# ViT tower with attention, routed mixture of experts and token mixing

A Trainium2 kernel in raw Bass, and a series of changes to it. Each change is traced through the code, then its result is given.

Five engine programs run side by side and are ordered by named semaphores that the producing instructions raise. Float32 operands are split into a high half written by act and a low half written by dve or pool, and `three` on pe sums three partial products. After attention and routing, while the shared expert runs, dve writes the largest expert load to `count_i`; pool, act, dve and pe each load it and branch. The `If` arms run seven experts over up to `SLOTS` gathered tokens, and the `Else` arms run them over all tokens with `dense_expert`; both add into banks 4 to 7. The gathered operands `xg_h` and `xg_l` lie in the first `G` = 512 columns of `xh` and `xl`, which hold the normalised tokens as two blocks of `NT` = 640 columns.

## The inputs

The reference program's inputs, by name, type and shape:

~~~text
x: float32 [16, 3, 96, 96]
L0_tok_W_lin: float32 [256, 768]
L0_tok_b_lin: float32 [256]
L0_tok_class_token: float32 [1, 1, 256]
L0_tok_position_embeddings: float32 [1, 37, 256]
L0_attn_w_q: float32 [256, 1024]
L0_attn_w_k: float32 [256, 1024]
L0_attn_w_v: float32 [256, 1024]
L0_attn_w_o: float32 [1024, 256]
L0_attn_rel_bias_table: float32 [32, 16]
L0_ffn_router_w: float32 [7, 256]
L0_ffn_w_gate: float32 [7, 256, 1024]
L0_ffn_w_up: float32 [7, 256, 1024]
L0_ffn_w_down: float32 [7, 1024, 256]
L0_ffn_sw_gate: float32 [1, 256, 1024]
L0_ffn_sw_up: float32 [1, 256, 1024]
L0_ffn_sw_down: float32 [1, 1024, 256]
L1_attn_W_delta: float32 [256, 256]
L1_attn_b_delta: float32 [256]
L1_attn_W_value: float32 [256, 256]
L1_attn_b_value: float32 [256]
L1_ffn_W_r: float32 [256, 256]
L1_ffn_W_k: float32 [256, 256]
L1_ffn_W_v: float32 [256, 256]
L1_ffn_mu_r: float32 [256]
L1_ffn_mu_k: float32 [256]
~~~

## The kernel

This version passes the check below. Parts that the changes do not touch are left out, as marked.

~~~python
import math
from contextlib import ExitStack
import numpy as np
import concourse.bass as bass
from concourse import mybir
F32 = mybir.dt.float32
F32R = mybir.dt.float32r
ACT = mybir.ActivationFunctionType
ALU = mybir.AluOpType
AX = mybir.AxisListType
P = 128
B = 16
PATCH = 16
GRID = 96 // PATCH
NP = GRID * GRID
T = NP + 1
N = B * T
D = 256
KD = D // P
FP = 3 * PATCH * PATCH
KF = FP // P
HEADS = 16
DH = 64
INNER = HEADS * DH
HP = INNER // P
HID = 1024
KH = HID // P
E = 7
NX = E + 1
C = 2
NC = N // C
BC = B // C
NPC = BC * NP
PAIRS = B // 2
PPC = PAIRS // C
NT = 640
TT = NT // P
T2 = 2 * T
SC = 2 * PPC * T2
MASK = -1e30
SLOTS = 256
ST = SLOTS // P
W1 = KD * HID
BUCKETS = 32
EPS = 1e-5
MC = [(0, 0), (1, 0), (0, 1), (1, 1)]
PB_POS, PB_CLS, PB_BLIN, PB_BD, PB_BV, PB_MUR, PB_MUK, PB_WR = 0, 74, 76, 78, 80, 82, 84, 86
PB = PB_WR + KD * E
CB_ID, CB_TRI, CB_OH = 0, P, P + E * E
CB = CB_OH + 100
RB_IOTA, RB_PART, RB_TRI, RB_ONES = 0, SLOTS, SLOTS + ST, SLOTS + ST + P
RB_REAL = RB_ONES + P
RB = RB_REAL + TT
def pat(a, off, *dims):
    return bass.AP(a.tensor, a.offset + off, [list(a.ap[0])] + [list(d) for d in dims])
def vit_tower(nc, patches, w_lin, par, const, table, w_q, w_k, w_v, w_o, w_gate, w_up, w_down, w_l1, rconst, out):
    ctx = ExitStack()
    with ctx:
        def sb(name, cols, dt=F32):
            return ctx.enter_context(nc.sbuf_tensor(name, [P, cols], dt))
        def sem(name):
            return ctx.enter_context(nc.semaphore(name))
# ... lines 63 to 87 left out
        ps = ctx.enter_context(nc.psum_tensor("ps", [P, 8, 512], F32))
        PW = KF * NPC * C
# ... lines 90 to 94 left out
        HR = 4 * NC
# ... lines 96 to 107 left out
        G = KD * SLOTS
# ... lines 109 to 112 left out
        XW = B * (T + 1)
# ... lines 114 to 125 left out
        bias_q = ptb[:, 0:HEADS * T]
        cbe = ptb[:, 0:N]
        ident = cb[:, CB_ID:CB_ID + P]
        XT = [(0, 4, 7, 0), (4, 7, 6, P), (7, 10, 7, 0)]
        assert XT[-1][1] == TT * KD
        LG0, POS0, CNT0 = 0, 48, 96
        count_i = ctx.enter_context(nc.sbuf_tensor("count_i", [P, 1], mybir.dt.int32))
        s = {n: sem(n) for n in (
            "d_par d_const d_table d_wlin d_l1 d_out "
            "const_set pad_set mask_set bias_mm bias_ev d_bias tok_hi tok_lo tok_mm cls_set h_ready "
            "ln_mean ln_xc ln_sq ln_var ln_std ln_rs ln_xn ln_hi ln_lo "
            "v_mm v_ev_act v_ev_dve q_mm k_mm q_ev k_ev sc_mm sc_ev maxed shifted expd summed recip normed "
            "pt_mm pt_ev ctx_mm ctx_hi ctx_lo wo_mm "
            "d_rc xt_mm xt_hi xt_lo sel_set pos_mm count_set "
            "g_mm g_silu g_mul g_hi g_lo g_row g_pt g_pg g_gath g_xh g_xl g_y g_yh g_yl g_chain "
            "rt_mm rt_shift rt_exp dve_chain comb_set cb_mm cb_ev up_lo gu_mm silu_ok gate_mul "
            "weighted cbe_set hid_hi hid_lo dn_mm moe_mm l1_hi l1_lo ra_mm ra_sig scan_chain "
            "mix_mul mix_ok mix_hi mix_lo mixk_lo rk_mm r_sig k_relu k_sq k_hi k_lo vv_mm out_ok").split()}
        d_patch = [sem(f"d_patch{i}") for i in range(3)]
        d_w = [sem(f"d_w{i}") for i in range(3)]
        w_hi = [sem(f"w_hi{i}") for i in range(3)]
        w_lo = [sem(f"w_lo{i}") for i in range(3)]
        WBASE = (1, 1, 2)
        def bank(k, cols=512, off=0):
            return ps[:, k, off:off + cols]
        def chunk(a, c, width=N):
            return pat(a, c * NC, [width, KD], [1, NC])
        block = ctx.enter_context(nc.Block())
        @block.sync
        def _(sp):
            sp.dma_start(wlin_s, w_lin).then_inc(s["d_wlin"], 16)
# ... lines 157 to 162 left out
            def part(p):
                return ws[:, p * W1:(p + 1) * W1]
            def rows(w, k):
                return w.rearrange("(k p) n -> p k n", p=P)
# ... lines 167 to 176 left out
            with sp.Fori(0, NX) as e:
                for p, w in ((0, w_gate), (1, w_up), (2, w_down)):
                    k = KD if p < 2 else KH
                    sp.wait_ge(w_lo[p], e + WBASE[p])
                    if p == 1:
                        sp.wait_ge(s["up_lo"], e + 1)
                    sp.dma_start(part(p).rearrange("p (k n) -> p k n", k=k),
                                 w[bass.ds(e, 1)].rearrange("o (k p) n -> p (o k) n", p=P)).then_inc(d_w[p], 16)
# ... lines 185 to 190 left out
        def _(pool):
# ... lines 192 to 198 left out
            def up_low(e):
                r = slice(W1 + W1 // 2, 2 * W1)
                pool.wait_ge(w_hi[1], e + 2)
                g.tensor_tensor(wl[:, r], ws[:, r], wh[:, r].bitcast(F32), ALU.subtract).then_inc(s["up_lo"], 1)
            def down_low(e):
                r = slice(2 * W1, 3 * W1)
                pool.wait_ge(w_hi[2], e + (WBASE[2] + 1))
                g.tensor_tensor(wl[:, r], ws[:, r], wh[:, r].bitcast(F32), ALU.subtract).then_inc(w_lo[2], 1)
            up_low(-1)
            for t in range(2 * HP + 1):
                if t < 2 * HP:
                    pool.wait_ge(s["maxed"], t + 1)
                    sc = pat(sreg[0:T2, :], (t % 3) * SC, [T2, 8], [1, T2])
                    g.tensor_tensor(sc, sc, pat(stat[0:T2, :], (t % 3) * 24, [1, 8], [0, T2]),
                                    ALU.subtract).then_inc(s["shifted"], 1)
                if t >= 1:
                    u = t - 1
                    pool.wait_ge(s["recip"], u + 1)
                    sc = pat(sreg[0:T2, :], (u % 3) * SC, [T2, 8], [1, T2])
                    g.tensor_tensor(sc, sc, pat(stat[0:T2, :], (u % 3) * 24 + 16, [1, 8], [0, T2]),
                                    ALU.mult).then_inc(s["normed"], 1)
            up_low(0)
            down_low(0)
            pool.wait_ge(s["count_set"], 1)
            with pool.If(pool.value_load(count_i[0:1, 0:1]) <= SLOTS):
                up_low(1)
                down_low(1)
                with pool.Fori(1, E) as e:
                    up_low(e + 1)
                    down_low(e + 1)
            with pool.Else():
                def dense_expert(e):
                    def weigh(u):
                        pool.wait_ge(s["gate_mul"], e * 16 + (u + 1))
                        pool.wait_ge(s["hid_lo"], e * 16 + (u - 1))
                        g.tensor_tensor(wprod_b[:, (u % 2) * NC:(u % 2 + 1) * NC],
                                        prod_b[:, (u % 2) * NC:(u % 2 + 1) * NC],
                                        cbe[:, (u // 8) * NC:(u // 8 + 1) * NC], ALU.mult).then_inc(s["weighted"], 1)
                    def low(u):
                        pool.wait_ge(s["hid_hi"], e * 16 + (u + 1))
                        g.tensor_tensor(hid_l[:, (u % 4) * NC:(u % 4 + 1) * NC],
                                        wprod_b[:, (u % 2) * NC:(u % 2 + 1) * NC],
                                        hid_h[:, (u % 4) * NC:(u % 4 + 1) * NC].bitcast(F32),
                                        ALU.subtract).then_inc(s["hid_lo"], 1)
                    weigh(0)
                    for u in range(1, 16):
                        weigh(u)
                        low(u - 1)
                    low(15)
                for i in range(2):
                    g.memset(wprod_b[:, i * NC:(i + 1) * NC], 0.0).then_inc(s["weighted"], 1)
                pool.wait_ge(s["cb_ev"], 2 * E)
                pool.wait_ge(s["weighted"], 2)
                with pool.Fori(1, NX) as e:
                    up_low(e)
                    g.tensor_copy(cbe, cbc[:, bass.ds((e - 1) * N, N)]).then_inc(s["cbe_set"], 1)
                    pool.wait_ge(s["cbe_set"], e)
                    dense_expert(e)
            for i in range(2, 5):
                r = slice(i * KD * D, (i + 1) * KD * D)
                pool.wait_ge(s["l1_hi"], i + 1)
                g.tensor_tensor(l1_l[:, r], l1_s[:, r], l1_h[:, r].bitcast(F32), ALU.subtract).then_inc(s["l1_lo"], 1)
            for c in range(C):
                pool.wait_ge(s["mix_hi"], 2 * c + 2)
                g.tensor_tensor(chunk(xk_l, c), chunk(tmp[3], c), chunk(xk_h, c).bitcast(F32),
                                ALU.subtract).then_inc(s["mixk_lo"], 1)
        @block.scalar
        def _(act):
            a = nc.scalar
            def w_high(p, n):
                a.activation(wh[:, p * W1:p * W1 + n], ws[:, p * W1:p * W1 + n], ACT.Copy).then_inc(w_hi[p], 1)
            act.wait_ge(s["d_wlin"], 16)
            a.activation(wh[:, 0:KF * D], wlin_s, ACT.Copy).then_inc(s["tok_hi"], 1)
            for i in range(3):
                n = PW // 3
                act.wait_ge(d_patch[i], 16)
                a.activation(patch_h[:, i * n:(i + 1) * n], patch_s[:, i * n:(i + 1) * n],
                             ACT.Copy).then_inc(s["tok_hi"], 1)
            act.wait_ge(d_w[2], 16)
            w_high(2, W1)
            def preload(func, j):
                a.activation(small[:, 8 + j:9 + j], eps[:, 0:1], func)
            def square(L, c):
                act.wait_ge(s["ln_xc"], 2 * L + c + 1)
                a.activation(chunk(sq[:], c), chunk(xc[:], c), ACT.Square).then_inc(s["ln_sq"], 1)
            def root(L, c):
                act.wait_ge(s["ln_var"], 2 * L + c + 1)
                a.activation(rstd[:, c * NC:(c + 1) * NC], bank(4 + 2 * c, NC), ACT.Sqrt,
                             bias=eps[:, 0:1]).then_inc(s["ln_std"], 1)
            def high(L, c):
                act.wait_ge(s["ln_xn"], 2 * L + c + 1)
                a.activation(chunk(xh[:], c, NT), chunk(xnf[:], c, NT), ACT.Copy).then_inc(s["ln_hi"], 1)
            def norm(L):
                square(L, 0)
# ... lines 293 to 304 left out
            for i in range(0, 2 * PAIRS, 2):
                act.wait_ge(s["v_mm"], i + 1)
                a.activation(v_all[0:T2, i * 512:(i + 1) * 512], ps[0:T2, i % 4, :], ACT.Copy).then_inc(s["v_ev_act"], 1)
                if i in (0, 2):
                    act.wait_ge(d_w[i // 2], 16)
# ... lines 310 to 314 left out
            def q_evac(n):
                hp, c = n // 2, n % 2
                act.wait_ge(s["q_mm"], n + 1)
                if hp >= 2:
                    act.wait_ge(s["sc_mm"], 2 * hp - 2)
                a.activation(qb[:, (hp % 2) * NT + c * NC:(hp % 2) * NT + (c + 1) * NC], bank(6, NC),
                             ACT.Copy).then_inc(s["q_ev"], 1)
            def k_evac(n):
                hp, c = n // 2, n % 2
                act.wait_ge(s["k_mm"], n + 1)
                if hp >= 2:
                    act.wait_ge(s["sc_mm"], 2 * hp - 2)
                a.activation(kb[:, (hp % 2) * N + c * NC:(hp % 2) * N + (c + 1) * NC], bank(7, NC),
                             ACT.Copy).then_inc(s["k_ev"], 1)
            for n in range(2):
                q_evac(n)
                k_evac(n)
            for t in range(2 * HP + 2):
                if t >= 2:
# ... lines 334 to 337 left out
                    a.activation(pat(ptb[0:T2, :], (v % 2) * SC, [SC // 2, 2], [1, SC // 2]),
                                 pat(ps[0:T2, 2, :], 0, [512, 2], [1, SC // 2]), ACT.Copy).then_inc(s["pt_ev"], 1)
                if t + 2 < 2 * HP:
                    q_evac(t + 2)
# ... lines 342 to 346 left out
                if t >= 2:
                    act.wait_ge(s["ctx_mm"], v + 1)
                    hp, c = v // 2, v % 2
                    a.activation(ctx_h[:, hp * N + c * NC:hp * N + (c + 1) * NC], bank(4 + v % 2, NC),
                                 ACT.Copy).then_inc(s["ctx_hi"], 1)
            act.dma_start(rcb, rconst).then_inc(s["d_rc"], 16)
            act.dma_start(l1_s, w_l1).then_inc(s["d_l1"], 16)
            def expert_high(p, e):
                act.wait_ge(d_w[p], e * 16 + 16 * (WBASE[p] + 1))
                w_high(p, W1)
# ... lines 357 to 366 left out
            high(1, 1)
            a.activation(ident_r, ident, ACT.Copy).then_inc(s["xt_hi"], 1)
            def silu(e, u):
                act.wait_ge(s["gu_mm"], e * 16 + (u + 1))
                if not (isinstance(e, int) and e == 0 and u < 2):
                    act.wait_ge(s["gate_mul"], e * 16 + (u - 1))
                a.activation(silu_b[:, (u % 2) * NC:(u % 2 + 1) * NC], bank(2 * (u % 2), NC),
                             ACT.Silu).then_inc(s["silu_ok"], 1)
            def shared_high(u):
                act.wait_ge(s["gate_mul"], u + 1)
                if u >= 4:
                    act.wait_ge(s["dn_mm"], u - 3)
                a.activation(hid_h[:, (u % 4) * NC:(u % 4 + 1) * NC], prod_b[:, (u % 2) * NC:(u % 2 + 1) * NC],
                             ACT.Copy).then_inc(s["hid_hi"], 1)
            def tokens_high(i):
                n0, n1, b, o = XT[i]
                act.wait_ge(s["xt_mm"], i + 1)
                a.activation(xt_h[:, n0 * P:n1 * P], bank(b, (n1 - n0) * P, o), ACT.Copy).then_inc(s["xt_hi"], 1)
            for u in range(16):
                silu(0, u)
                if u >= 1:
                    shared_high(u - 1)
                if u == 2:
                    act.wait_ge(s["rt_shift"], 1)
                    a.activation(route[:, 80:115], route[:, 80:115], ACT.Exp).then_inc(s["rt_exp"], 1)
                if 3 <= u < 6:
                    tokens_high(u - 3)
# ... lines 394 to 396 left out
            act.wait_ge(s["g_gath"], 1)
            a.activation(xg_h, bank(0), ACT.Copy).then_inc(s["g_xh"], 1)
            act.wait_ge(s["dn_mm"], 16)
            expert_high(2, 1)
            def dense_expert(e):
                def high(u):
                    act.wait_ge(s["weighted"], e * 16 + (u - 13))
                    act.wait_ge(s["dn_mm"], e * 16 + (u - 3))
                    a.activation(hid_h[:, (u % 4) * NC:(u % 4 + 1) * NC], wprod_b[:, (u % 2) * NC:(u % 2 + 1) * NC],
                                 ACT.Copy).then_inc(s["hid_hi"], 1)
                silu(e, 0)
                for u in range(1, 16):
                    silu(e, u)
                    high(u - 1)
                high(15)
            act.wait_ge(s["count_set"], 1)
            with act.If(act.value_load(count_i[0:1, 0:1]) <= SLOTS):
                def gathered_expert(e, final):
                    x = e - 1
                    def silu(i):
                        act.wait_ge(s["g_mm"], x * 4 + (i + 1))
                        b = 2 if i == 2 else 0
                        a.activation(pat(silu_g, (i % 2) * G, [SLOTS, 2], [1, SLOTS]),
                                     pat(bank(b), 0, [512, 2], [1, SLOTS]), ACT.Silu).then_inc(s["g_silu"], 1)
                    def high(i):
                        act.wait_ge(s["g_mul"], x * 4 + (i + 1))
                        a.activation(gh_h[:, i * G:(i + 1) * G], prod_g[:, (i % 2) * G:(i % 2 + 1) * G],
                                     ACT.Copy).then_inc(s["g_hi"], 1)
                    for i in range(3):
                        silu(i)
                        high(i)
                    silu(3)
                    if not final:
                        expert_high(0, e + 1)
                    high(3)
                    if not final:
                        expert_high(1, e + 1)
                        act.wait_ge(s["g_gath"], x + 2)
                        a.activation(xg_h, bank(0), ACT.Copy).then_inc(s["g_xh"], 1)
                    act.wait_ge(s["g_y"], x + 1)
                    act.wait_ge(s["g_pt"], x + 1)
                    for st in range(ST):
                        a.activation(y_h[:, st * D:(st + 1) * D], bank(2 + st, D), ACT.Copy,
                                     scale=cw_slot[:, st:st + 1]).then_inc(s["g_yh"], 1)
                    if not final:
                        expert_high(2, e + 1)
                gathered_expert(1, False)
                with act.Fori(2, E) as e:
                    gathered_expert(e, False)
                gathered_expert(E, True)
            with act.Else():
                dense_expert(1)
                with act.Fori(2, NX) as e:
                    act.wait_ge(s["gate_mul"], e * 16)
                    expert_high(0, e)
                    expert_high(1, e)
                    act.wait_ge(s["dn_mm"], e * 16)
                    expert_high(2, e)
                    dense_expert(e)
            preload(ACT.Sqrt, 3)
            act.wait_ge(s["d_l1"], 16)
            act.wait_ge(s["moe_mm"], 1)
            for i in range(5):
                r = slice(i * KD * D, (i + 1) * KD * D)
                a.activation(l1_h[:, r], l1_s[:, r], ACT.Copy).then_inc(s["l1_hi"], 1)
            norm(2)
            for i, (m, c) in enumerate(MC):
# ... lines 464 to 466 left out
            def previous(c):
                act.wait_ge(s["ln_xn"], 8 + 2 * c)
                for k in range(2):
                    for m in range(KD):
                        j = 2 * k + m
                        a.activation(pat(tmp[(4, 1)[k]], m * N + c * NC, [T, BC], [1, T]),
                                     pat(xnf[:], m * XW + c * BC * (T + 1), [T + 1, BC], [1, T]),
                                     ACT.Copy, scale=small[:, 4 + j:5 + j]).then_inc(s["mix_mul"], 1)
            def mix_high(c):
                for k in range(2):
                    act.wait_ge(s["mix_ok"], 4 * c + 2 * k + 2)
                    a.activation(chunk((xh[:, 0:KD * N], xk_h)[k], c), chunk(tmp[2 + k], c),
                                 ACT.Copy).then_inc(s["mix_hi"], 1)
            preload(ACT.Sqrt, 5)
            square(3, 0)
# ... lines 482 to 490 left out
            for i, (m, c) in enumerate(MC):
# ... lines 492 to 494 left out
                if m == KD - 1:
# ... lines 496 to 498 left out
                    act.wait_ge(s["k_sq"], c + 1)
                    a.activation(chunk(xh[:], c), chunk(tmp[4], c), ACT.Copy).then_inc(s["k_hi"], 1)
        @block.vector
        def _(dve):
            v = nc.vector
            chain = [0]
            def link(ins):
                chain[0] += 1
                ins.then_inc(s["dve_chain"], 1)
                dve.wait_ge(s["dve_chain"], chain[0])
            def sub(o, x, hi):
                return v.tensor_tensor(o, x, hi.bitcast(F32), ALU.subtract)
            def w_low(p, n):
                return sub(wl[:, p * W1:p * W1 + n], ws[:, p * W1:p * W1 + n],
                           wh[:, p * W1:p * W1 + n]).then_inc(w_lo[p], 1)
            dve.wait_ge(s["tok_hi"], 1)
            sub(wl[:, 0:KF * D], wlin_s, wh[:, 0:KF * D]).then_inc(s["tok_lo"], 1)
            for i in range(3):
                n = PW // 3
                dve.wait_ge(s["tok_hi"], i + 2)
                r = slice(i * n, (i + 1) * n)
                sub(patch_l[:, r], patch_s[:, r], patch_h[:, r]).then_inc(s["tok_lo"], 1)
            dve.wait_ge(s["bias_mm"], 1)
            v.tensor_copy(pat(bias_q[0:T, :], 0, [T, HEADS], [1, 32]),
# ... lines 523 to 539 left out
            def centre(L, c):
                dve.wait_ge(s["ln_mean"], 2 * L + c + 1)
                v.tensor_tensor(chunk(xc[:], c), chunk(hT[:], c), pat(bank(2 * c), 0, [0, KD], [1, NC]),
                                ALU.subtract).then_inc(s["ln_xc"], 1)
            def invert(L, c):
                r = rstd[:, c * NC:(c + 1) * NC]
                dve.wait_ge(s["ln_std"], 2 * L + c + 1)
                v.reciprocal(r, r).then_inc(s["ln_rs"], 1)
                dve.wait_ge(s["ln_rs"], 2 * L + c + 1)
            def normal(L, c):
                invert(L, c)
                v.tensor_tensor(chunk(xnf[:], c, NT), chunk(xc[:], c), pat(rstd[:], c * NC, [0, KD], [1, NC]),
                                ALU.mult).then_inc(s["ln_xn"], 1)
            def low(L, c):
                dve.wait_ge(s["ln_hi"], 2 * L + c + 1)
                sub(chunk(xl[:], c, NT), chunk(xnf[:], c, NT), chunk(xh[:], c, NT)).then_inc(s["ln_lo"], 1)
            def norm_rest(L):
                for c in range(C):
                    normal(L, c)
                    low(L, c)
            def norm(L):
                centre(L, 0)
                centre(L, 1)
                norm_rest(L)
# ... lines 564 to 602 left out
            def expert_low(p, e):
                dve.wait_ge(w_hi[p], e + (WBASE[p] + 1))
                w_low(p, W1 // 2 if p == 1 else W1)
# ... lines 606 to 618 left out
            def shared_low(u):
                dve.wait_ge(s["hid_hi"], u + 1)
                if u >= 4:
                    dve.wait_ge(s["dn_mm"], u - 3)
                r = slice((u % 4) * NC, (u % 4 + 1) * NC)
                sub(hid_l[:, r], prod_b[:, (u % 2) * NC:(u % 2 + 1) * NC], hid_h[:, r]).then_inc(s["hid_lo"], 1)
            jj = ([8, TT], [0, E], [1, E])
            ee = ([8, TT], [1, E], [0, E])
            three = ([49, TT], [E, E], [1, E])
            def rank_experts():
                dve.wait_ge(s["rt_mm"], 1)
                link(v.tensor_copy(lg, bank(6, 40, LG0)))
                link(v.tensor_tensor(pat(gt, 0, *three), pat(lg, 0, *jj), pat(lg, 0, *ee), ALU.is_gt))
# ... lines 632 to 641 left out
            def shift_logits():
                link(v.tensor_reduce(mx5, pat(lg, 0, [8, TT], [1, E]), AX.X, ALU.max))
                v.tensor_tensor(pat(ex, 0, [E, TT], [1, E]), pat(lg, 0, [8, TT], [1, E]),
                                pat(mx5, 0, [1, TT], [0, E]), ALU.subtract).then_inc(s["rt_shift"], 1)
            def token_weights():
                dve.wait_ge(s["rt_exp"], 1)
                link(v.tensor_tensor(ex, ex, selm, ALU.mult))
                link(v.tensor_reduce(sm5, pat(ex, 0, [E, TT], [1, E]), AX.X, ALU.add))
                link(v.reciprocal(sm5, sm5))
                v.memset(pat(comb, E, [8, TT]), 1.0).then_inc(s["comb_set"], 1)
                v.tensor_tensor(pat(comb, 0, [8, TT], [1, E]), pat(ex, 0, [E, TT], [1, E]),
                                pat(sm5, 0, [1, TT], [0, E]), ALU.mult).then_inc(s["comb_set"], 1)
            def slots():
                dve.wait_ge(s["pos_mm"], 1)
# ... lines 656 to 661 left out
                link(v.tensor_reduce(count, bank(6, E, CNT0), AX.X, ALU.max))
                v.tensor_copy(count_i[:], count).then_inc(s["count_set"], 1)
            def tokens_low(i):
                n0, n1, b, o = XT[i]
                dve.wait_ge(s["xt_hi"], i + 2)
                r = slice(n0 * P, n1 * P)
                sub(xt_l[:, r], bank(b, (n1 - n0) * P, o), xt_h[:, r]).then_inc(s["xt_lo"], 1)
            LINKS = 3
            def columns(x, n):
                def glink(ins, j):
                    ins.then_inc(s["g_chain"], 1)
                    dve.wait_ge(s["g_chain"], n + j)
# ... lines 674 to 683 left out
            def slot_at(x):
                return slot.rearrange("p (t e) -> p t e", e=8)[:, :, bass.ds(x, 1)]
            def comb_at(x):
                return comb.rearrange("p (t e) -> p t e", e=8)[:, :, bass.ds(x, 1)]
# ... lines 688 to 693 left out
            for u in range(16):
                r = slice((u % 2) * NC, (u % 2 + 1) * NC)
                dve.wait_ge(s["silu_ok"], u + 1)
                if u >= 2:
                    dve.wait_ge(s["hid_hi"], u - 1)
                    dve.wait_ge(s["hid_lo"], u - 1)
                v.tensor_tensor(prod_b[:, r], silu_b[:, r], bank(2 * (u % 2) + 1, NC),
                                ALU.mult).then_inc(s["gate_mul"], 1)
                if u >= 1:
                    shared_low(u - 1)
# ... lines 704 to 712 left out
                if u == 10:
                    dve.wait_ge(s["comb_set"], 2)
                    dve.wait_ge(s["count_set"], 1)
                    columns(0, 0)
            shared_low(15)
            expert_low(0, 1)
            expert_low(1, 1)
            dve.wait_ge(s["g_gath"], 1)
            v.tensor_copy(xg_l, bank(1)).then_inc(s["g_xl"], 1)
            def dense_expert(e):
                for u in range(16):
                    dve.wait_ge(s["silu_ok"], e * 16 + (u + 1))
                    dve.wait_ge(s["weighted"], e * 16 + (u - 15))
                    r = slice((u % 2) * NC, (u % 2 + 1) * NC)
                    v.tensor_tensor(prod_b[:, r], silu_b[:, r], bank(2 * (u % 2) + 1, NC),
                                    ALU.mult).then_inc(s["gate_mul"], 1)
            with dve.If(dve.value_load(count_i[0:1, 0:1]) <= SLOTS):
                def gathered_expert(e, final):
                    x = e - 1
                    def gate(i):
                        dve.wait_ge(s["g_silu"], x * 4 + (i + 1))
                        b = 2 if i == 2 else 0
                        v.tensor_tensor(pat(prod_g, (i % 2) * G, [SLOTS, 2], [1, SLOTS]),
                                        pat(silu_g, (i % 2) * G, [SLOTS, 2], [1, SLOTS]),
                                        pat(bank(b), SLOTS, [512, 2], [1, SLOTS]), ALU.mult).then_inc(s["g_mul"], 1)
                    def low(i):
                        dve.wait_ge(s["g_hi"], x * 4 + (i + 1))
                        sub(gh_l[:, i * G:(i + 1) * G], prod_g[:, (i % 2) * G:(i % 2 + 1) * G],
                            gh_h[:, i * G:(i + 1) * G]).then_inc(s["g_lo"], 1)
                    gate(0)
                    low(0)
                    dve.wait_ge(s["g_row"], x + 1)
                    v.tensor_reduce(cw_slot, pat(bank(3), 256, [2, ST], [1, 2]), AX.X, ALU.add)
                    for st in range(ST):
                        w = v.tensor_scalar(pt[:, st * N:(st + 1) * N], pat(bank(2), 0, [1, N]),
                                            rcb[:, RB_PART + st:RB_PART + st + 1], None, ALU.is_equal)
                    w.then_inc(s["g_pt"], 1)
                    gate(1)
                    if not final:
                        columns(e, LINKS * e)
                    low(1)
                    gate(2)
                    low(2)
                    gate(3)
                    if not final:
                        expert_low(0, e + 1)
                    low(3)
                    if not final:
                        expert_low(1, e + 1)
                        dve.wait_ge(s["g_gath"], x + 2)
                        v.tensor_copy(xg_l, bank(1)).then_inc(s["g_xl"], 1)
                    dve.wait_ge(s["g_pt"], x + 1)
                    for st in range(ST):
                        r = slice(st * D, (st + 1) * D)
                        dve.wait_ge(s["g_yh"], x * ST + (st + 1))
                        v.scalar_tensor_tensor(out=y_l[:, r], in0=bank(2 + st, D), scalar=cw_slot[:, st:st + 1],
                                               in1=y_h[:, r].bitcast(F32), op0=ALU.mult,
                                               op1=ALU.subtract).then_inc(s["g_yl"], 1)
                gathered_expert(1, False)
                with dve.Fori(2, E) as e:
                    gathered_expert(e, False)
                gathered_expert(E, True)
            with dve.Else():
                expert_low(2, 1)
                for e in range(E):
                    dve.wait_ge(s["cb_mm"], e + 1)
                    b = 2 * (e % 2)
                    v.tensor_copy(cbc[:, e * N:e * N + 512], bank(b)).then_inc(s["cb_ev"], 1)
                    v.tensor_copy(cbc[:, e * N + 512:(e + 1) * N], bank(b + 1, N - 512)).then_inc(s["cb_ev"], 1)
                dense_expert(1)
                with dve.Fori(2, NX) as e:
                    for p in range(3):
                        expert_low(p, e)
                    dense_expert(e)
            for i in range(2):
                r = slice(i * KD * D, (i + 1) * KD * D)
                dve.wait_ge(s["l1_hi"], i + 1)
                sub(l1_l[:, r], l1_s[:, r], l1_h[:, r]).then_inc(s["l1_lo"], 1)
            for i, (m, c) in enumerate(MC):
                dve.wait_ge(s["moe_mm"], i + 1)
# ... lines 793 to 818 left out
            def normal_spread(c):
                for m in range(KD):
                    v.tensor_tensor(pat(xnf[:], m * XW + c * BC * (T + 1) + 1, [T + 1, BC], [1, T]),
                                    pat(xc[:], m * N + c * NC, [T, BC], [1, T]),
                                    pat(rstd[:], c * NC, [T, BC], [1, T]), ALU.mult).then_inc(s["ln_xn"], 1)
# ... lines 824 to 834 left out
            def mix_low(c):
                dve.wait_ge(s["mix_hi"], 2 * c + 1)
                dve.wait_ge(s["mix_ok"], 4 * c + 2)
                sub(chunk(xl[:, 0:KD * N], c), chunk(tmp[2], c), chunk(xh[:, 0:KD * N], c)).then_inc(s["mix_lo"], 1)
            invert(3, 0)
            normal_spread(0)
# ... lines 841 to 846 left out
            for c in range(C):
                dve.wait_ge(s["k_relu"], c + 1)
                v.tensor_tensor(chunk(tmp[4], c), chunk(tmp[1], c), chunk(tmp[1], c), ALU.mult).then_inc(s["k_sq"], 1)
                dve.wait_ge(s["k_hi"], c + 1)
                sub(chunk(xl[:], c), chunk(tmp[4], c), chunk(xh[:], c)).then_inc(s["k_lo"], 1)
            for i, (m, c) in enumerate(MC):
                r = slice(m * N + c * NC, m * N + (c + 1) * NC)
# ... lines 854 to 858 left out
        def _(pe):
            mm = nc.tensor.matmul
            def three(o, a_h, a_l, b_h, b_l, start, stop):
                mm(o, a_h, b_h, start=start, stop=False)
                mm(o, a_h, b_l, start=False, stop=False)
                return mm(o, a_l, b_h, start=False, stop=stop)
# ... lines 865 to 880 left out
            def mean(L, c):
                pe.wait_ge(s["h_ready"], 4 * L + 2 * c + 2)
                for k in range(KD):
                    w = mm(bank(2 * c, NC), ones[:], hT[:, k * N + c * NC:k * N + (c + 1) * NC],
                           start=(k == 0), stop=(k == KD - 1))
                w.then_inc(s["ln_mean"], 1)
            def variance(L, c):
                pe.wait_ge(s["ln_sq"], 2 * L + c + 1)
                for k in range(KD):
                    w = mm(bank(4 + 2 * c, NC), ones[:], sq[:, k * N + c * NC:k * N + (c + 1) * NC],
                           start=(k == 0), stop=(k == KD - 1))
                w.then_inc(s["ln_var"], 1)
            def norm(L):
                mean(L, 0)
                mean(L, 1)
                variance(L, 0)
                variance(L, 1)
# ... lines 898 to 983 left out
            def gate_up(e, u):
                c, j = u // KH, u % KH
                if not (isinstance(e, int) and e == 0 and u < 2):
                    pe.wait_ge(s["gate_mul"], e * 16 + (u - 1))
                for q in range(2):
                    for k in range(KD):
                        w_ = slice(q * W1 + k * HID + j * P, q * W1 + k * HID + (j + 1) * P)
                        x_ = slice(k * NT + c * NC, k * NT + (c + 1) * NC)
                        w = three(bank(2 * (u % 2) + q, NC), wh[:, w_], wl[:, w_], xh[:, x_], xl[:, x_],
                                  k == 0, k == KD - 1)
                w.then_inc(s["gu_mm"], 1)
            def down(e, u, first=False):
                c, j = u // KH, u % KH
                pe.wait_ge(s["hid_lo"], e * 16 + (u + 1))
                x_ = slice((u % 4) * NC, (u % 4 + 1) * NC)
                for m in range(KD):
                    w_ = slice(2 * W1 + j * D + m * P, 2 * W1 + j * D + (m + 1) * P)
                    w = three(bank(4 + 2 * c + m, NC), wh[:, w_], wl[:, w_], hid_h[:, x_], hid_l[:, x_],
                              first, False)
                w.then_inc(s["dn_mm"], 1)
            def logits():
                pe.wait_ge(s["ln_lo"], 4)
                for t in range(TT):
                    for k in range(KD):
                        w = mm(bank(6, E, LG0 + t * 8), xnf[:, k * NT + t * P:k * NT + (t + 1) * P],
                               pb[:, PB_WR + k * E:PB_WR + (k + 1) * E], start=(k == 0), stop=(k == KD - 1))
                w.then_inc(s["rt_mm"], 1)
            def turn_tokens(i):
                n0, n1, b, o = XT[i]
# ... lines 1013 to 1040 left out
            pe.wait_ge(w_lo[1], WBASE[1] + 1)
            pe.wait_ge(s["up_lo"], 2)
            pe.wait_ge(s["ln_lo"], 3)
            gate_up(0, 0)
            gate_up(0, 1)
            logits()
            for u in range(2, 16):
# ... lines 1048 to 1053 left out
                if u == 15:
                    pe.wait_ge(s["gate_mul"], 15)
                    gather(1)
                down(0, u - 2, first=u - 2 in (0, KH))
# ... lines 1058 to 1064 left out
            down(0, 15)
            def dense_expert(e):
                pe.wait_ge(w_lo[0], e + (WBASE[0] + 1))
                pe.wait_ge(w_lo[1], e + (WBASE[1] + 1))
                pe.wait_ge(s["up_lo"], e + 2)
                gate_up(e, 0)
                gate_up(e, 1)
                for u in range(2, 16):
                    gate_up(e, u)
                    if u == 2:
                        pe.wait_ge(w_lo[2], e + (WBASE[2] + 1))
                    down(e, u - 2)
                down(e, 14)
                down(e, 15)
            pe.wait_ge(s["count_set"], 1)
            with pe.If(pe.value_load(count_i[0:1, 0:1]) <= SLOTS):
                def scatter(x):
                    pe.wait_ge(s["g_yl"], x * ST)
                    pe.wait_ge(s["g_yh"], x * ST)
                    pe.wait_ge(s["g_pt"], x)
                    for i, (m, c) in enumerate(MC):
                        for st in range(ST):
                            for y in (y_h, y_l):
                                mm(bank(4 + i, NC), y[:, st * D + m * P:st * D + (m + 1) * P],
                                       pt[:, st * N + c * NC:st * N + (c + 1) * NC], start=False, stop=False)
                def gathered_expert(e, final=False, first=False):
                    x = e - 1
                    def gate_up(i):
                        b = 2 if i == 2 else 0
                        for jj in range(2):
                            j = 2 * i + jj
                            for q in range(2):
                                for k in range(KD):
                                    w_ = slice(q * W1 + k * HID + j * P, q * W1 + k * HID + (j + 1) * P)
                                    x_ = slice(k * SLOTS, (k + 1) * SLOTS)
                                    w = three(ps[:, b + jj, q * SLOTS:(q + 1) * SLOTS], wh[:, w_], wl[:, w_],
                                              xg_h[:, x_], xg_l[:, x_], k == 0, k == KD - 1)
                        w.then_inc(s["g_mm"], 1)
                    def down(i):
                        pe.wait_ge(s["g_lo"], x * 4 + (i + 1))
                        for j in (2 * i, 2 * i + 1):
                            w_ = slice(2 * W1 + j * D, 2 * W1 + (j + 1) * D)
                            for st in range(ST):
                                h_ = slice(j * SLOTS + st * P, j * SLOTS + (st + 1) * P)
                                w = three(bank(2 + st, D), gh_h[:, h_], gh_l[:, h_], wh[:, w_], wl[:, w_],
                                          j == 0, j == KH - 1)
                        return w
                    pe.wait_ge(w_lo[0], e + (WBASE[0] + 1))
                    pe.wait_ge(w_lo[1], e + (WBASE[1] + 1))
                    pe.wait_ge(s["up_lo"], e + 2)
                    pe.wait_ge(s["g_xh"], x + 1)
                    pe.wait_ge(s["g_xl"], x + 1)
                    gate_up(0)
                    if not first:
                        scatter(x)
                    for t in range(TT):
                        mm(ps[:, 2 + t // 4, (t % 4) * P:(t % 4 + 1) * P], pat(slot_r, t, [0, P]), ident_r,
                           start=True, stop=True)
                    for st in range(ST):
                        for t in range(TT):
                            w = mm(bank(3, 2, 256 + 2 * st), pg[:, t * SLOTS + st * P:t * SLOTS + (st + 1) * P],
                                   cw_r[:, 2 * t:2 * t + 2], start=(t == 0), stop=(t == TT - 1))
                    w.then_inc(s["g_row"], 1)
                    pe.wait_ge(s["g_mul"], x * 4 + 1)
                    gate_up(1)
                    pe.wait_ge(s["g_pt"], x + 1)
                    gate_up(2)
                    pe.wait_ge(s["g_mul"], x * 4 + 2)
                    gate_up(3)
                    pe.wait_ge(s["g_mul"], x * 4 + 3)
                    pe.wait_ge(w_lo[2], e + (WBASE[2] + 1))
                    for i in range(3):
                        down(i)
                    if not final:
                        pe.wait_ge(s["g_mul"], x * 4 + 4)
                        gather(x + 2)
                    down(3).then_inc(s["g_y"], 1)
                gathered_expert(1, first=True)
                with pe.Fori(2, E) as e:
                    gathered_expert(e)
                gathered_expert(E, final=True)
                scatter(E)
            with pe.Else():
                pe.wait_ge(s["gate_mul"], 16)
                pe.wait_ge(s["g_xh"], 1)
                pe.wait_ge(s["g_xl"], 1)
                pe.wait_ge(s["comb_set"], 2)
                for e in range(E):
                    if e >= 2:
                        pe.wait_ge(s["cb_ev"], 2 * (e - 1))
                    for t in range(TT):
                        w = mm(ps[:, 2 * (e % 2) + t // 4, (t % 4) * P:(t % 4 + 1) * P],
                               pat(comb, t * 8 + e, [0, P]), ident, start=True, stop=True)
                    w.then_inc(s["cb_mm"], 1)
                pe.wait_ge(s["cb_ev"], 2 * E)
                with pe.Fori(1, NX) as e:
                    dense_expert(e)
            for i in range(4):
                mm(bank(4 + i, P), zero[:], ident, start=False, stop=True).then_inc(s["moe_mm"], 1)
            norm(2)
            def last(w, k, m):
                return slice((w * KD + k) * D + m * P, (w * KD + k) * D + (m + 1) * P)
# ... lines 1167 to 1205 left out
def routing_constants():
    p, f = np.arange(P), np.float32
    return np.concatenate([
        np.tile(np.arange(SLOTS), (P, 1)).astype(f),
        (p[:, None] + P * np.arange(ST)[None, :]).astype(f),
        (p[:, None] < p[None, :]).astype(f),
        np.ones((P, P), f),
        (p[:, None] + P * np.arange(TT)[None, :] < N).astype(f)], axis=1)
def kernel(**inputs):
# ... lines 1215 to 1217 left out
    def tiles(a):
        return np.ascontiguousarray(a.reshape(-1, P, a.shape[-1]).transpose(1, 0, 2).reshape(P, -1))
# ... lines 1220 to 1225 left out
    tri = np.tile((np.arange(E)[None, :] < np.arange(E)[:, None]).astype(np.float32).reshape(1, -1), (P, 1))
# ... lines 1227 to 1242 left out
    for name, a in arrays.items():
        a = np.ascontiguousarray(a)
        feed[f"in_{name}"] = a
        args.append(nc.dram_tensor(f"in_{name}", a.shape, mybir.dt.from_np(a.dtype), kind="ExternalInput").ap())
    o = nc.dram_tensor("out_h", (D, N), F32, kind="ExternalOutput").ap()
# ... lines 1248 to 1251 left out
~~~

## The check

Each version is built for the chip and then run in the instruction-level simulator with its race detector on. The run must end, and the outputs must be finite and agree with the reference within bounds. A version can fail by a data race (a PSUM bank conflict among them), a semaphore race, a deadlock, NaN or inf, wrong values, a read of memory that it has not written, or a refusal by the build. The simulator fills memory that was never written with NaN and refuses most reads of bytes that still belong to an earlier tile.

## Change 1, to the kernel above

~~~diff
--- before.py
+++ after.py
@@ -138,7 +138,7 @@
             "pt_mm pt_ev ctx_mm ctx_hi ctx_lo wo_mm "
             "d_rc xt_mm xt_hi xt_lo sel_set pos_mm count_set "
             "g_mm g_silu g_mul g_hi g_lo g_row g_pt g_pg g_gath g_xh g_xl g_y g_yh g_yl g_chain "
-            "rt_mm rt_shift rt_exp dve_chain comb_set cb_mm cb_ev up_lo gu_mm silu_ok gate_mul "
+            "rt_mm rt_shift rt_exp dve_chain comb_set back_hi back_lo cb_mm cb_ev up_lo gu_mm silu_ok gate_mul "
             "weighted cbe_set hid_hi hid_lo dn_mm moe_mm l1_hi l1_lo ra_mm ra_sig scan_chain "
             "mix_mul mix_ok mix_hi mix_lo mixk_lo rk_mm r_sig k_relu k_sq k_hi k_lo vv_mm out_ok").split()}
         d_patch = [sem(f"d_patch{i}") for i in range(3)]
@@ -410,7 +410,7 @@
                     high(u - 1)
                 high(15)
             act.wait_ge(s["count_set"], 1)
-            with act.If(act.value_load(count_i[0:1, 0:1]) <= SLOTS):
+            with act.If(act.value_load(count_i[0:1, 0:1]) <= 100):
                 def gathered_expert(e, final):
                     x = e - 1
                     def silu(i):
@@ -445,6 +445,8 @@
                     gathered_expert(e, False)
                 gathered_expert(E, True)
             with act.Else():
+                act.wait_ge(s["g_xh"], 1)
+                a.activation(xg_h, xnf[:, 0:G], ACT.Copy).then_inc(s["back_hi"], 1)
                 dense_expert(1)
                 with act.Fori(2, NX) as e:
                     act.wait_ge(s["gate_mul"], e * 16)
~~~

The change declares `back_hi` and `back_lo`, lowers act's branch bound to 100, and adds to act's `Else` a copy of `xnf[:, 0:G]` into `xg_h`. Two things are to be checked: whether act takes the same arm as pool, dve and pe for the loaded `count_i`, and whether `xh` and `xl` together hold the normalised tokens wherever `dense_expert` runs.

act compares `count_i` with 100; pool, dve and pe compare it with `SLOTS` = 256. `token_weights` normalises over several experts per token, so at least 1184 assignments over 7 experts make the count 170 or more, and act takes `Else`. Up to 256 the others take `If`. There `gathered_expert(1, first=True)` on pe reads `xg_h` in `gate_up(0)` after `g_xh` and `g_xl` reach 1, which the copies before the branch supply. act's `Else` adds only a wait for `g_xh` at 1 before its new copy into `xg_h`, and nothing that act waited for earlier depends on that read. It posts `back_hi`, a name this diff brings in and nothing waits on. The matmul's read and the copy's write have no order: a data race. Above 256, `gate_up` of `dense_expert` reads `xh` without waiting on `back_hi` either.

The halves do not match: the copy rewrites `xh`, while `xl` keeps the gathered low half. act would also stop for `gu_mm` at 17, which pe's `If` arm does not post. pe reaches `gate_up(0)` before any wait on act's arm, so the race is met first.

Verdict: it fails with a data race.

Result: the version failed with a data race.

~~~text
RaceCondition: Single-core race (core 0)
READ(xn_hi) without proper synchronization with prior op WRITE(xn_hi) which is Activation instruction #158, but this READ is only synchronized with Activation instructions through #156.
Prior Instruction I-844 : ACT Activation wait:S[g_xh]>=1 out=[dt.float32r@xn_hi_set:[[1280, 128], [1, 512]]] in=[dt.float32@xn_f32_set:[[1280, 128], [1, 512]], 0, 1, 0] func=ActivationFunctionType.Copy  update:S[back_hi]++1
Current Instruction I-3607 :  PE Matmult wait:S[g_xl]>=1 out=[dt.float32@ps_set:[[4096, 128], [1, 256]]] in=[dt.float32r@xn_hi_set:[[1280, 128], [1, 256]], dt.float32r@w_hi_set:[[6144, 128], [1, 128]]] start_tensor_calc=True stop_tensor_calc=False tile_size=(128, 128) tile_position=(0, 0) 
~~~

## Change 2, to the kernel above

~~~diff
--- before.py
+++ after.py
@@ -138,7 +138,7 @@
             "pt_mm pt_ev ctx_mm ctx_hi ctx_lo wo_mm "
             "d_rc xt_mm xt_hi xt_lo sel_set pos_mm count_set "
             "g_mm g_silu g_mul g_hi g_lo g_row g_pt g_pg g_gath g_xh g_xl g_y g_yh g_yl g_chain "
-            "rt_mm rt_shift rt_exp dve_chain comb_set cb_mm cb_ev up_lo gu_mm silu_ok gate_mul "
+            "rt_mm rt_shift rt_exp dve_chain comb_set back_hi back_lo cb_mm cb_ev up_lo gu_mm silu_ok gate_mul "
             "weighted cbe_set hid_hi hid_lo dn_mm moe_mm l1_hi l1_lo ra_mm ra_sig scan_chain "
             "mix_mul mix_ok mix_hi mix_lo mixk_lo rk_mm r_sig k_relu k_sq k_hi k_lo vv_mm out_ok").split()}
         d_patch = [sem(f"d_patch{i}") for i in range(3)]
@@ -220,7 +220,7 @@
             up_low(0)
             down_low(0)
             pool.wait_ge(s["count_set"], 1)
-            with pool.If(pool.value_load(count_i[0:1, 0:1]) <= SLOTS):
+            with pool.If(pool.value_load(count_i[0:1, 0:1]) <= 100):
                 up_low(1)
                 down_low(1)
                 with pool.Fori(1, E) as e:
@@ -410,7 +410,7 @@
                     high(u - 1)
                 high(15)
             act.wait_ge(s["count_set"], 1)
-            with act.If(act.value_load(count_i[0:1, 0:1]) <= SLOTS):
+            with act.If(act.value_load(count_i[0:1, 0:1]) <= 100):
                 def gathered_expert(e, final):
                     x = e - 1
                     def silu(i):
@@ -445,6 +445,8 @@
                     gathered_expert(e, False)
                 gathered_expert(E, True)
             with act.Else():
+                act.wait_ge(s["g_xh"], 1)
+                a.activation(xg_h, xnf[:, 0:G], ACT.Copy).then_inc(s["back_hi"], 1)
                 dense_expert(1)
                 with act.Fori(2, NX) as e:
                     act.wait_ge(s["gate_mul"], e * 16)
@@ -773,6 +775,9 @@
                     gathered_expert(e, False)
                 gathered_expert(E, True)
             with dve.Else():
+                dve.wait_ge(s["g_xl"], 1)
+                dve.wait_ge(s["back_hi"], 1)
+                sub(xg_l, xnf[:, 0:G], xg_h).then_inc(s["back_lo"], 1)
                 expert_low(2, 1)
                 for e in range(E):
                     dve.wait_ge(s["cb_mm"], e + 1)
@@ -1077,7 +1082,7 @@
                 down(e, 14)
                 down(e, 15)
             pe.wait_ge(s["count_set"], 1)
-            with pe.If(pe.value_load(count_i[0:1, 0:1]) <= SLOTS):
+            with pe.If(pe.value_load(count_i[0:1, 0:1]) <= 100):
                 def scatter(x):
                     pe.wait_ge(s["g_yl"], x * ST)
                     pe.wait_ge(s["g_yh"], x * ST)
@@ -1146,8 +1151,7 @@
                 scatter(E)
             with pe.Else():
                 pe.wait_ge(s["gate_mul"], 16)
-                pe.wait_ge(s["g_xh"], 1)
-                pe.wait_ge(s["g_xl"], 1)
+                pe.wait_ge(s["back_lo"], 1)
                 pe.wait_ge(s["comb_set"], 2)
                 for e in range(E):
                     if e >= 2:
~~~

The change lowers the bound to 100 on pool, act and pe, and adds an `Else` rewrite of `xg_h` and `xg_l` from `xnf`, with pe waiting on `back_lo`. Two things are to be checked: whether dve takes the same arm as the other engines for every `count_i`, and whether the `sub` that posts `back_lo` runs whenever pe waits for it.

dve still compares `count_i` with `SLOTS` = 256, while pool, act and pe compare it with 100. `token_weights` normalises over several experts per token, so at least 1184 assignments over 7 experts make the count 170 or more. In the kernel above a count over 256 would run `dense_expert` on `xh` columns that `xg_h` had overwritten, and that kernel passes the check, so the count is at most 256. dve takes `If`; the other three take `Else`.

The `sub` that posts `back_lo` stands only in dve's `Else`, so `back_lo` stays 0 and pe stops at `pe.wait_ge(s["back_lo"], 1)`. dve is in `gathered_expert(1, False)`, where `gate(0)` waits for `g_silu` at 1; act posts `g_silu` only in its `If` arm. act has posted `back_hi` and waits in `silu(1, 0)` for `gu_mm` at 17, which pe posts after the `back_lo` wait. pool waits for `cb_ev` at 14, which only dve's `Else` posts. sync waits for `up_lo` at 3, and pool has posted 2. Every engine waits on another: a deadlock.

Verdict: it deadlocks.

Result: the version deadlocked.

~~~text
DeadlockException: Deadlock detected!
simulate(): machine quiescent with 17 timeline(s) still parked — deadlock:
  core 0 I-1639: parked on SemWait { wait: SyncWait { sync_type: semaphore, id: 155, ant_name: Some("g_silu"), wait_mode: sem_ge_imm, wait_value: Some(1), wait_reg: None }, receive_overhead_ns: 7 }
  core 0 I-1641: parked on DeviceAcquire { device: Engine { engine: DVE, component: WAIT_STAGE }, role: OTHER, parts: DeviceParts { mask: 65535, mode: 0 } }
  core 0 I-1643: parked on DeviceAcquire { device: Engine { engine: DVE, component: WAIT_STAGE }, role: OTHER, parts: DeviceParts { mask: 65535, mode: 0 } }
  core 0 I-1644: parked on DeviceAcquire { device: Engine { engine: DVE, component: WAIT_STAGE }, role: OTHER, parts: DeviceParts { mask: 65535, mode: 0 } }
[cut]
~~~

## Change 3, to the kernel above

~~~diff
--- before.py
+++ after.py
@@ -138,7 +138,7 @@
             "pt_mm pt_ev ctx_mm ctx_hi ctx_lo wo_mm "
             "d_rc xt_mm xt_hi xt_lo sel_set pos_mm count_set "
             "g_mm g_silu g_mul g_hi g_lo g_row g_pt g_pg g_gath g_xh g_xl g_y g_yh g_yl g_chain "
-            "rt_mm rt_shift rt_exp dve_chain comb_set cb_mm cb_ev up_lo gu_mm silu_ok gate_mul "
+            "rt_mm rt_shift rt_exp dve_chain comb_set back_hi back_lo cb_mm cb_ev up_lo gu_mm silu_ok gate_mul "
             "weighted cbe_set hid_hi hid_lo dn_mm moe_mm l1_hi l1_lo ra_mm ra_sig scan_chain "
             "mix_mul mix_ok mix_hi mix_lo mixk_lo rk_mm r_sig k_relu k_sq k_hi k_lo vv_mm out_ok").split()}
         d_patch = [sem(f"d_patch{i}") for i in range(3)]
@@ -410,7 +410,7 @@
                     high(u - 1)
                 high(15)
             act.wait_ge(s["count_set"], 1)
-            with act.If(act.value_load(count_i[0:1, 0:1]) <= SLOTS):
+            with act.If(act.value_load(count_i[0:1, 0:1]) <= 100):
                 def gathered_expert(e, final):
                     x = e - 1
                     def silu(i):
@@ -445,6 +445,8 @@
                     gathered_expert(e, False)
                 gathered_expert(E, True)
             with act.Else():
+                act.wait_ge(s["g_xh"], 1)
+                a.activation(xg_h, xnf[:, 0:G], ACT.Copy).then_inc(s["back_hi"], 1)
                 dense_expert(1)
                 with act.Fori(2, NX) as e:
                     act.wait_ge(s["gate_mul"], e * 16)
@@ -726,7 +728,7 @@
                     r = slice((u % 2) * NC, (u % 2 + 1) * NC)
                     v.tensor_tensor(prod_b[:, r], silu_b[:, r], bank(2 * (u % 2) + 1, NC),
                                     ALU.mult).then_inc(s["gate_mul"], 1)
-            with dve.If(dve.value_load(count_i[0:1, 0:1]) <= SLOTS):
+            with dve.If(dve.value_load(count_i[0:1, 0:1]) <= 100):
                 def gathered_expert(e, final):
                     x = e - 1
                     def gate(i):
@@ -773,6 +775,9 @@
                     gathered_expert(e, False)
                 gathered_expert(E, True)
             with dve.Else():
+                dve.wait_ge(s["g_xl"], 1)
+                dve.wait_ge(s["back_hi"], 1)
+                sub(xg_l, xnf[:, 0:G], xg_h).then_inc(s["back_lo"], 1)
                 expert_low(2, 1)
                 for e in range(E):
                     dve.wait_ge(s["cb_mm"], e + 1)
@@ -1077,7 +1082,7 @@
                 down(e, 14)
                 down(e, 15)
             pe.wait_ge(s["count_set"], 1)
-            with pe.If(pe.value_load(count_i[0:1, 0:1]) <= SLOTS):
+            with pe.If(pe.value_load(count_i[0:1, 0:1]) <= 100):
                 def scatter(x):
                     pe.wait_ge(s["g_yl"], x * ST)
                     pe.wait_ge(s["g_yh"], x * ST)
@@ -1146,8 +1151,7 @@
                 scatter(E)
             with pe.Else():
                 pe.wait_ge(s["gate_mul"], 16)
-                pe.wait_ge(s["g_xh"], 1)
-                pe.wait_ge(s["g_xl"], 1)
+                pe.wait_ge(s["back_lo"], 1)
                 pe.wait_ge(s["comb_set"], 2)
                 for e in range(E):
                     if e >= 2:
~~~

The change lowers the bound to 100 on act, dve and pe, and adds an `Else` rewrite of `xg_h` and `xg_l` from `xnf`, with pe waiting on `back_lo`. Two things are to be checked: whether pool takes the same arm as the other engines for every `count_i`, and whether `weighted` and `hid_lo` receive the increments that `dense_expert` on the other engines awaits.

pool still compares `count_i` with `SLOTS` = 256, while act, dve and pe compare it with 100. `token_weights` normalises over several experts per token, so at least 1184 assignments over 7 experts make the count 170 or more. In the kernel above a count over 256 would run `dense_expert` on overwritten `xh` columns, and that kernel passes, so the count is at most 256. pool takes `If`, the others `Else`. pool's `down_low(1)` waits for `w_hi[2]` at 4 and writes `wl` from `2 * W1` to `3 * W1`, columns 4096 to 6143. dve's `expert_low(2, 1)` waits for the same `w_hi[2]` at 4, and `w_low(2, W1)` writes the same columns. No wait stands between the two writes: a data race. Both also raise `w_lo[2]`, so its count runs ahead.

`weighted` stays 0, since the memsets and `weigh` are in pool's `Else`; dve's `dense_expert(1)` would wait for 1, and pe for `gate_mul` at 17, ahead of its wait for `hid_lo` at 17. `expert_low(2, 1)` comes before `dense_expert(1)` on dve, so the race is met first.

Verdict: it fails with a data race.

Result: the version failed with a data race.

~~~text
RaceCondition: Single-core race (core 0)
WRITE(w_lo) without proper synchronization with prior op WRITE(w_lo) which is Pool instruction #49, but this WRITE is only synchronized with Pool instructions through #47.
Prior Instruction I-182 :  PL TensorTensor wait:S[w_hi2]>=4 out=[dt.float32r@w_lo_set+4096:[[6144, 128], [1, 2048]]] in=[dt.float32@w_stage_set+4096:[[6144, 128], [1, 2048]], dt.float32@w_hi_set+4096:[[6144, 128], [1, 2048]]] op=AluOpType.subtract  update:S[w_lo2]++1
Current Instruction I-1805 : DVE TensorTensor wait:S[w_hi2]>=4 out=[dt.float32r@w_lo_set+4096:[[6144, 128], [1, 2048]]] in=[dt.float32@w_stage_set+4096:[[6144, 128], [1, 2048]], dt.float32@w_hi_set+4096:[[6144, 128], [1, 2048]]] op=AluOpType.subtract  update:S[w_lo2]++1
~~~

## Change 4, to the kernel above

~~~diff
--- before.py
+++ after.py
@@ -138,7 +138,7 @@
             "pt_mm pt_ev ctx_mm ctx_hi ctx_lo wo_mm "
             "d_rc xt_mm xt_hi xt_lo sel_set pos_mm count_set "
             "g_mm g_silu g_mul g_hi g_lo g_row g_pt g_pg g_gath g_xh g_xl g_y g_yh g_yl g_chain "
-            "rt_mm rt_shift rt_exp dve_chain comb_set cb_mm cb_ev up_lo gu_mm silu_ok gate_mul "
+            "rt_mm rt_shift rt_exp dve_chain comb_set back_hi back_lo cb_mm cb_ev up_lo gu_mm silu_ok gate_mul "
             "weighted cbe_set hid_hi hid_lo dn_mm moe_mm l1_hi l1_lo ra_mm ra_sig scan_chain "
             "mix_mul mix_ok mix_hi mix_lo mixk_lo rk_mm r_sig k_relu k_sq k_hi k_lo vv_mm out_ok").split()}
         d_patch = [sem(f"d_patch{i}") for i in range(3)]
@@ -220,7 +220,7 @@
             up_low(0)
             down_low(0)
             pool.wait_ge(s["count_set"], 1)
-            with pool.If(pool.value_load(count_i[0:1, 0:1]) <= SLOTS):
+            with pool.If(pool.value_load(count_i[0:1, 0:1]) <= 100):
                 up_low(1)
                 down_low(1)
                 with pool.Fori(1, E) as e:
@@ -410,7 +410,7 @@
                     high(u - 1)
                 high(15)
             act.wait_ge(s["count_set"], 1)
-            with act.If(act.value_load(count_i[0:1, 0:1]) <= SLOTS):
+            with act.If(act.value_load(count_i[0:1, 0:1]) <= 100):
                 def gathered_expert(e, final):
                     x = e - 1
                     def silu(i):
@@ -445,6 +445,8 @@
                     gathered_expert(e, False)
                 gathered_expert(E, True)
             with act.Else():
+                act.wait_ge(s["g_xh"], 1)
+                a.activation(xg_h, xnf[:, 0:G], ACT.Copy).then_inc(s["back_hi"], 1)
                 dense_expert(1)
                 with act.Fori(2, NX) as e:
                     act.wait_ge(s["gate_mul"], e * 16)
@@ -726,7 +728,7 @@
                     r = slice((u % 2) * NC, (u % 2 + 1) * NC)
                     v.tensor_tensor(prod_b[:, r], silu_b[:, r], bank(2 * (u % 2) + 1, NC),
                                     ALU.mult).then_inc(s["gate_mul"], 1)
-            with dve.If(dve.value_load(count_i[0:1, 0:1]) <= SLOTS):
+            with dve.If(dve.value_load(count_i[0:1, 0:1]) <= 100):
                 def gathered_expert(e, final):
                     x = e - 1
                     def gate(i):
@@ -773,6 +775,9 @@
                     gathered_expert(e, False)
                 gathered_expert(E, True)
             with dve.Else():
+                dve.wait_ge(s["g_xl"], 1)
+                dve.wait_ge(s["back_hi"], 1)
+                sub(xg_l, xnf[:, 0:G], xg_h).then_inc(s["back_lo"], 1)
                 expert_low(2, 1)
                 for e in range(E):
                     dve.wait_ge(s["cb_mm"], e + 1)
@@ -1077,7 +1082,7 @@
                 down(e, 14)
                 down(e, 15)
             pe.wait_ge(s["count_set"], 1)
-            with pe.If(pe.value_load(count_i[0:1, 0:1]) <= SLOTS):
+            with pe.If(pe.value_load(count_i[0:1, 0:1]) <= 100):
                 def scatter(x):
                     pe.wait_ge(s["g_yl"], x * ST)
                     pe.wait_ge(s["g_yh"], x * ST)
~~~

The change lowers the bound to 100 on all four engines and rewrites `xg_h` and `xg_l` from `xnf` in the `Else` arms, keeping pe's waits on `g_xh` and `g_xl`. Two things are to be checked: whether pe's later waits, such as `cb_ev`, order both rewrites before `gate_up` of `dense_expert`, and whether `xnf[:, 0:G]` still holds the normalised tokens when act and dve read it.

act's copy posts `back_hi`. dve waits for `g_xl` and `back_hi` at 1, runs `sub(xg_l, xnf[:, 0:G], xg_h)`, then `expert_low(2, 1)`, then 7 × 2 = 14 copies that post `cb_ev`. The Trainium skill's page "VectorE: DVE Perf Modes" reports that a Vector write which the very next op reads stale is no longer stale with one op in between, and the page "TensorE: Matmul & The Clock Gate" says that DVE is strict FIFO; here `expert_low(2, 1)` and 13 copies stand between the `sub` and the last copy. pe's `pe.wait_ge(s["cb_ev"], 2 * E)` needs all 14, so both rewrites precede `dense_expert`. The shared expert's reads of `xh` are over too: act passed `dn_mm` at 16, posted after `gate_up(0, 15)`, and the page "TensorE: Matmul & The Clock Gate" says matmuls finish in program order.

`normal(1, c)` put block `k` = 0 at columns 0 to 591 of `xnf`, so 0 to 511 are the columns from which `high` and `low` made `xh` and `xl`. Copy and subtract make the same halves again. The next normalisation, `norm(2)`, follows the arms; dve's wait on `back_hi` puts act's read of `xnf` before dve's later write. With one bound of 100, all four engines take the same arm.

Verdict: it passes the check.

Result: the version passed the check.
